# A change to a kernel

A Trainium2 kernel in raw Bass. Each change is traced through the code before it is run; then its result is given, and at the end why.

## The kernel

This version passes the check below. Parts that the changes do not touch are left out, as marked.

~~~python
import math
from contextlib import ExitStack
import numpy as np
import concourse.bass as bass
from concourse import mybir
F32 = mybir.dt.float32
BF16 = mybir.dt.bfloat16
F16 = mybir.dt.float16
I32 = mybir.dt.int32
ALU = mybir.AluOpType
ACT = mybir.ActivationFunctionType
AX = mybir.AxisListType.X
P = 128
MAGIC = 12582912.0
LOW = -1.0e38
PAD_LO = 128.0
LN_EPS = 1e-05
class Sizes:
    def __init__(self, x, dst, Wk, Wa, w_time):
        self.N, self.IN = x.shape
        self.E = dst.shape[0]
# ... lines 22 to 24 left out
        self.H = 4
# ... lines 26 to 29 left out
        self.NO = -(-self.N // P)
        self.LAST = self.N - (self.NO - 1) * P
        used = (self.N + self.T * (P - 1)) // P
        self.NBT = -(-used // (2 * self.B)) * 2
        self.NTT = self.NBT * self.B
        self.CN = self.N // P
        self.CE = self.E // P
        self.REST = self.E - self.CE * P
        self.SG = 16
        self.LN = self.SG // 2
        self.CT = -(-(self.CE + (self.REST > 0)) // (2 * self.SG)) * 2 * self.SG
# ... lines 41 to 46 stand in the diff
        self.NT2 = self.NB * 32
        self.VW = self.PROJ + 2 * self.TD
        self.FREE = self.NT - self.E // P
        self.KW = self.PROJ + self.TD
        self.TW = self.KW + self.DK + self.PROJ
        self.REC = 8
        self.ONE, self.OWN, self.LO, self.SRC, self.SLOT = 3, 4, 5, 6, 7
# ... lines 54 to 56 left out
        self.NOW = 3
        self.LATER = self.G - self.NOW
# ... lines 59 to 63 left out
    def link(ins):
        n[0] += 1
        ins.then_inc(sem, 1)
        eng.wait_ge(sem, base + n[0])
# ... lines 68 to 78 left out
    def pb(self, name, shape=(P, 512), dt=F32):
        return self.ctx.enter_context(self.nc.psum_tensor(f"{self.tag}_{name}", list(shape), dt))
# ... lines 81 to 122 left out
def group_nodes(nc, k, S, ntype, slots, w, *params):
    T, NO, CN, NTT, N = S.T, S.NO, S.CN, S.NTT, S.N
# ... lines 125 to 127 left out
    with ExitStack() as ctx:
# ... lines 129 to 136 left out
        st = s.sb("st", [P, 6, T])
        sti = s.sb("sti", [P, T], I32)
# ... lines 139 to 166 left out
        def _(pool):
            last_slot = nc.gpsimd.to_reg(P * NTT - 1)
# ... lines 169 to 175 left out
            for c in range(NO):
                nc.gpsimd.indirect_dma_start(slots, bass.IndirectOffsetOnAxis(addr[:, c:c + 1], 0), ids[:, c:c + 1], None,
                                             bounds_check=last_slot, oob_is_err=False).then_inc(s_scat, 16)
# ... lines 179 to 189 left out
        def _(dve):
# ... lines 191 to 195 left out
            link(nc.vector.tensor_scalar(inval[:], ty[:], float(T), float(1 << 20), ALU.is_ge, ALU.mult))
# ... lines 197 to 203 left out
            link(nc.vector.tensor_copy(st[:, 0, :], place[:, :, NO - 1]))
            link(nc.vector.tensor_tensor(place[:], place[:], col[:], ALU.subtract))
            link(nc.vector.tensor_tensor(st[:, 1, :], st[:, 0, :], place[:, :, 0], ALU.subtract))
# ... lines 207 to 241 left out
def project(nc, k, S, x, w, table, joint):
    H, DK, PROJ, T, KC, B, NBT, N, IN = S.H, S.DK, S.PROJ, S.T, S.KC, S.B, S.NBT, S.N, S.IN
    TAIL = PROJ - (H - 1) * DK
    WN, QO = S.TW, S.KW
    RB = 4
    RK = 3
    with ExitStack() as ctx:
# ... lines 249 to 255 left out
        s_wq, s_clr, s_xT, s_xTc, s_p, s_kv, s_turn, s_dve, s_x = [
            s.sem(n) for n in ("wq", "clr", "xT", "xTc", "p", "kv", "turn", "dve", "x")]
        s_g = [s.sem(f"g{h}") for h in range(RB)]
        s_sc = [s.sem(f"sc{h}") for h in range(RK)]
        block = ctx.enter_context(nc.Block())
        @block.sync
        def _(sp):
            sp.dma_start(joint[:, S.OUT:], x).then_inc(s_x, 16)
            for h in range(RK):
                sp.wait_ge(s_sc[h], 16 * B * ((NBT + RK - 1 - h) // RK))
            sp.wait_ge(s_x, 16)
        @block.gpsimd
        def _(pool):
            last_node = nc.gpsimd.to_reg(N - 1)
            def gathers(n):
                if n >= RB:
                    pool.wait_ge(s_xT, 2 * (n - RB + 1))
                    pool.sem_inc(s_turn, 1)
# ... lines 274 to 280 left out
            pool.sem_inc(s_turn, 1)
            for n in range(RB - 1):
                gathers(n)
            for n in range(NBT):
                if n + RB - 1 < NBT:
                    gathers(n + RB - 1)
                for j in range(B):
                    pool.wait_ge(s_kv, n * B + j + 1)
                    pool.sem_inc(s_turn, 1)
                    nc.gpsimd.indirect_dma_start(table, bass.IndirectOffsetOnAxis(k.nodes[:, n * B + j:n * B + j + 1], 0), kv[n % RK][:, j, :], None,
                                                 bounds_check=last_node, oob_is_err=False).then_inc(s_sc[n % RK], 16)
        @block.tensor
        def _(pe):
# ... lines 294 to 305 left out
            for n in range(NBT):
# ... lines 307 to 309 left out
                for j in range(B):
# ... lines 311 to 314 left out
                    for c in range(KC):
                        last = nc.tensor.matmul(pP[j][:, 0:WN], xT[n % 2][:, j, c * P:(c + 1) * P],
                                                W[:].rearrange("p c t n -> p c (t n)")[:, c, bass.ds(types[j] * WN, WN)],
# ... lines 318 to 328 left out
        def _(dve):
            link, _ = chain(dve, s_dve)
            dve.wait_ge(s_w, 16 * (3 * KC + 3))
            for to, of in ((W, Wqr), (bias, bqr)):
# ... lines 333 to 340 left out
                if to is W:
# ... lines 342 to 344 left out
            for n in range(NBT):
                types = tile_types(nc, k, S, nc.vector, n)
                if n >= RK:
                    dve.wait_ge(s_sc[n % RK], 16 * B * (n // RK))
                for j in range(B):
                    dve.wait_ge(s_p, n * B + j + 1)
                    nc.vector.tensor_tensor(kv[n % RK][:, j, :], pP[j][:, 0:WN], flat[:, bass.ds(types[j] * WN, WN)], ALU.add).then_inc(s_kv, 1)
def one_hots(nc, S, k, oh_lo, oh_hi, piece, ramp_hi, par, col):
    for d in range(2):
        nc.vector.tensor_tensor(oh_lo[:, par, d], bc(piece[:, d, 0, bass.ds(col, S.SG)], 1, P), k.ramp16[:], ALU.is_equal)
        last = nc.vector.tensor_tensor(oh_hi[:, par, d], bc(piece[:, d, 1, bass.ds(col, S.SG)], 1, S.NO), ramp_hi[:], ALU.is_equal)
    return last
def sort_edges(nc, k, S, src, dst, edge_attr, recs, otile1, bys):
    CT, SG, NO = S.CT, S.SG, S.NO
    with ExitStack() as ctx:
# ... lines 360 to 373 left out
        place_edges(nc, k, S, recs, bys, tails, own, piece, inval, ln, ramp_hi, oh_lo, oh_hi, tri, sel, block4, base)
def count_owners(nc, k, S, src, dst, edge_attr, recs, otile1, tails, own, piece, inval, ln, ramp_hi, oh_lo, oh_hi, tri, sel, block4, base):
    CT, CE, REST, SG, NO, NT = S.CT, S.CE, S.REST, S.SG, S.NO, S.NT
# ... lines 377 to 380 left out
    with ExitStack() as ctx:
# ... lines 382 to 388 left out
        st = s.sb("st", [P, 5, NO])
        sti = s.sb("sti", [P, NO], I32)
# ... lines 391 to 397 left out
        s_in, s_ea, s_dve, s_c, s_oh, s_h, s_hc, s_o, s_oc, s_ot, s_rec, s_pad, s_prep = [
            s.sem(n) for n in ("in", "ea", "dve", "c", "oh", "h", "hc", "o", "oc", "ot", "rec", "pad", "prep")]
        block = ctx.enter_context(nc.Block())
        @block.sync
        def _(sp):
            sp.wait_ge(s_c, 1)
            for d, a in enumerate((dst, src)):
                sp.dma_start(raw[:, d, 0:CE], a[0:CE * P].rearrange("(p c) -> p c", p=P)).then_inc(s_in, 16)
                if REST:
                    sp.dma_start(raw[0:REST, d, CE:CE + 1], a[CE * P:].unsqueeze(1)).then_inc(s_in, 16)
            sp.wait_ge(s_c, 2)
            sp.dma_start(ea[:, 0:CE, :], edge_attr[0:CE * P, :].rearrange("(p c) f -> p c f", p=P)).then_inc(s_ea, 16)
            if REST:
                sp.dma_start(ea[0:REST, CE, :], edge_attr[CE * P:, :]).then_inc(s_ea, 16)
# ... lines 412 to 420 left out
        def _(act):
            act.wait_ge(s_ea, 32 if REST else 16)
# ... lines 423 to 440 left out
        def _(dve):
# ... lines 442 to 448 left out
            nc.vector.memset(padrec[:, :, S.LO:S.LO + 1], PAD_LO)
            nc.vector.memset(padrec[:, :, S.SLOT:S.SLOT + 1].bitcast(I32), 1 << 24).then_inc(s_rec, 1)
            link(nc.vector.tensor_scalar(st[:, 0, :], k.ramp[:, 0:NO], float(P), None, ALU.mult))
            link(nc.vector.tensor_copy(ramp_hi[:], bc(st[:, 0, :], 2, SG)))
            dve.wait_ge(s_in, 64 if REST else 32)
# ... lines 454 to 457 left out
            link(nc.vector.tensor_scalar(inval[:], own[:, 0, :], 100.0 * P, float(1 << 20), ALU.is_ge, ALU.mult))
            with dve.Fori(0, NG // 2) as i:
                for par in range(2):
                    dve.wait_ge(s_h, 2 * i + par)
                    one_hots(nc, S, k, oh_lo, oh_hi, piece, ramp_hi, par, (2 * i + par) * SG).then_inc(s_oh, 1)
            dve.wait_ge(s_h, NG + 1)
            for d in range(2):
                last = nc.vector.tensor_copy(hs[:, d].rearrange("p l o -> p (l o)"), pH[d][:, 0:LN * NO])
            link(last)
            nc.vector.tensor_reduce(tot[:], hs[:].rearrange("p d l o -> p d o l"), op=ALU.add, axis=AX).then_inc(s_hc, 1)
# ... lines 468 to 476 stand in the diff
                                                    op0=ALU.mult, op1=ALU.add))
                for n in range(1, LN):
                    link(nc.vector.tensor_tensor(base[:, d, n, :], base[:, d, n - 1, :], hs[:, d, n - 1, :], ALU.add))
                link(nc.vector.tensor_tensor(junk[:], st[:, 3, :], k.ident[:, 0:NO], ALU.mult))
                link(nc.vector.tensor_reduce(stc[:, d:d + 1], junk[:], op=ALU.add, axis=AX))
                dve.wait_ge(s_prep, 1)
                nc.vector.tensor_scalar(ge[:], ramp_ti[:], stc[0:NO, d:d + 1], None, ALU.is_ge).then_inc(s_oc, 1)
                if d:
                    link(nc.vector.tensor_scalar(tails[:], st[0:1, 2, :], -2.0, 0.0, ALU.add, ALU.max))
# ... lines 486 to 491 left out
        def _(pe):
# ... lines 493 to 495 left out
            with pe.Fori(0, NG // 2) as i:
# ... lines 497 to 512 left out
def place_edges(nc, k, S, recs, bys, tails, own, piece, inval, ln, ramp_hi, oh_lo, oh_hi, tri, sel, block4, base):
    CT, SG, NO, NT, REC, LN = S.CT, S.SG, S.NO, S.NT, S.REC, S.LN
# ... lines 515 to 517 left out
    with ExitStack() as ctx:
# ... lines 519 to 539 left out
        s_stage, s_oh, s_rowp, s_rows, s_tps, s_tlo, s_l, s_selr, s_addr, s_link, s_turn, s_rec, s_whole = [
            s.sem(n) for n in ("stage", "oh", "rowp", "rows", "tps", "tlo", "l", "selr", "addr", "link", "turn", "rec", "whole")]
# ... lines 542 to 547 left out
        def _(sp):
            rows_of = bys.rearrange("(p c) f -> p c f", p=P)
            sp.wait_ge(s_none, 2)
            sp.dma_start(rows_of[:, NT - S.FREE:NT, :], bc(none[:], 1, S.FREE)).then_inc(s_clear, 16)
            for o in range(0, NO, 7):
                n = min(7, NO - o)
                _, at = nc.values_load_multi_w_load_instructions(
                    tails[0:1, o:o + n], engines=[nc.sync.engine], min_val=0, max_val=NT - 2,
                    skip_runtime_bounds_check_because="an owner's last tiles")
                for i, c in enumerate(at):
                    sp.wait_ge(s_clear, 16 * (o + i + 1))
                    sp.dma_start(rows_of[:, bass.ds(c, 2), :], bc(none[:], 1, 2)).then_inc(s_clear, 16)
            sp.wait_ge(s_clear, 16 * (NO + 1))
        @block.scalar
        def _(act):
            def stage(g, par):
                nc.scalar.activation(own_g[:, par], own[:, :, bass.ds(g * SG, SG)], ACT.Copy)
                nc.scalar.activation(piece_g[:, par, 0:4 * SG].rearrange("p (d a t) -> p d a t", d=2, a=2), piece[:, :, :, bass.ds(g * SG, SG)], ACT.Copy).then_inc(s_stage, 1)
# ... lines 566 to 578 left out
            def body(g, par, i, more):
# ... lines 580 to 583 left out
                nc.scalar.activation(rec[:, par, :, 0:3], ln[:, bass.ds(g * SG, SG), :], ACT.Copy)
                nc.scalar.activation(rec[:, par, :, S.OWN], own[:, 0, bass.ds(g * SG, SG)], ACT.Copy)
                nc.scalar.activation(rec[:, par, :, S.LO], piece[:, 0, 0, bass.ds(g * SG, SG)], ACT.Copy)
                nc.scalar.activation(rec[:, par, :, S.SRC], own[:, 1, bass.ds(g * SG, SG)], ACT.Copy).then_inc(s_rec, 1)
# ... lines 588 to 647 left out
        def _(dve):
# ... lines 649 to 654 left out
            PER = 5
            def owner_rows(g, par):
                dve.wait_ge(s_rowp, g + 1)
                nc.vector.tensor_tensor(rows[:, par], bc(pR[0:64, 0, :], 1, 4), block4[:], ALU.mult).then_inc(s_rows, 1)
            def low_parts(d, n):
                dve.wait_ge(s_cur[d], n + 1)
                nc.vector.scalar_tensor_tensor(out=cur[:, d, 1, :], in0=pC[d][:, 0:LO], scalar=0.25, in1=cur[:, d, 0, :],
                                               op0=ALU.mult, op1=ALU.subtract).then_inc(s_low[d], 1)
# ... lines 663 to 666 left out
            def body(g, par, i, more):
                link, n_link = chain(dve, s_link, g * PER)
                for u in range(U):
                    d, half, n = u % 2, u // 2, U * g + u
                    for b in range(2):
                        dve.wait_ge(s_b[b], n + 1)
                        for t in range(4):
                            c = half * LN + 4 * b + t
                            last = nc.vector.scalar_tensor_tensor(
                                out=junk[:, b, t, :], in0=pB[b][:, t, :], scalar=own_g[:, par, d, c:c + 1], in1=tri[:],
                                op0=ALU.is_equal, op1=ALU.mult, accum_out=below[:, par, d, c:c + 1])
# ... lines 678 to 684 left out
                    nc.vector.tensor_tensor(prod[:, u % 2], pL[u % 2][:, 0:LO].rearrange("p (t o) -> p t o", t=LN),
                                            oh_hi[:, par, d, :, half * LN:(half + 1) * LN].rearrange("p o t -> p t o"),
                                            ALU.mult).then_inc(s_selr, 1)
# ... lines 688 to 692 left out
                link(nc.vector.scalar_tensor_tensor(out=slot_i[:], in0=found[:, par], scalar=4.0, in1=below[:, par], op0=ALU.mult, op1=ALU.add))
                nc.vector.tensor_scalar(slot_l[:], slot_i[:], P - 1, None, ALU.bitwise_and)
                link(nc.vector.tensor_scalar(slot_i[:], slot_i[:], 7, None, ALU.logical_shift_right))
                link(nc.vector.scalar_tensor_tensor(out=slot[:], in0=slot_l[:], scalar=float(NT), in1=slot_i[:], op0=ALU.mult, op1=ALU.add))
                dve.wait_ge(s_scat[par], i * (16 * SG))
                link(nc.vector.tensor_tensor(addr[:, par], slot[:], bc(inval[:, bass.ds(g * SG, SG)], 1, 2), ALU.add))
                nc.vector.tensor_copy(rec[:, par, :, S.SLOT].bitcast(I32), addr[:, par, 1, :]).then_inc(s_addr, 1)
                assert n_link[0] == PER, n_link
            in_turns(dve, NG, body)
        @block.gpsimd
        def _(pool):
            last_slot = nc.gpsimd.to_reg(P * NT - 1)
            def body(g, par, i, more):
                pool.wait_ge(s_rec, g + 1)
                pool.wait_ge(s_addr, g + 2)
                pool.sem_inc(s_turn, 1)
                for t in range(SG):
                    nc.gpsimd.indirect_dma_start(recs, bass.IndirectOffsetOnAxis(addr[:, par, 0, t:t + 1], 0),
                                                 rec[:, par, t, :], None, bounds_check=last_slot,
# ... lines 712 to 715 left out
def angle_table(nc, k, S, s, w_time, b_time, blk):
    G, TD, REC = S.G, S.TD, S.REC
# ... lines 718 to 734 left out
    def _(dve):
        link, _ = chain(dve, s_dve)
        link(nc.vector.memset(blk[:], 0.0))
        dve.wait_ge(s_w, 32)
        link(nc.vector.tensor_scalar(wb[:, 0:2 * TD], wb[:, 0:2 * TD], 1.0 / (2 * math.pi), None, ALU.mult))
        nc.vector.tensor_scalar(bq[:].rearrange("p (a b) -> p a b", a=3), bc(wb[:, TD:2 * TD], 1, 3), 0.25, None, ALU.add).then_inc(s_blk, 1)
def ring(j, size):
    return j % size
def turn_of(i, j, size, period):
# ... lines 744 to 750 stand in the diff
    QT = DK - TD
    F3 = 3 * TD
    HG = G // 2
    XT = HG * F3
    RW = TD + S.TW + TD
    RQ = TD + S.KW
    R = 3
    PER = 12
    TAIL = NS - NS // PER * PER
    NOW = S.NOW
    assert TAIL >= 4
    with ExitStack() as ctx:
# ... lines 763 to 767 left out
        row = [s.sb(f"row{n}", [P, G, RW]) for n in range(R)]
        kc = [s.sb(f"kc{n}", [P, G, DK + KE]) for n in range(2)]
        pb = [s.sb(f"pb{n}", [P, G, RC]) for n in range(R)]
# ... lines 771 to 774 left out
        oh = s.sb("oh", [P, P, G], BF16)
# ... lines 776 to 782 left out
        pU = [pX[:, 0:XT].rearrange("p (t f) -> p t f", f=F3), s.pb("pU", [P, HG, F3])[:]]
        (s_tab, s_oh, s_ot, s_otc, s_gat, s_ev, s_own, s_att, s_dve, s_sco, s_clr, s_turn, s_lob, s_of, s_lt, s_ltc, s_sin, s_sinv, s_q) = [
            s.sem(n) for n in ("tab", "oh", "ot", "otc", "gat", "ev", "own", "att", "dve", "sco", "clr", "turn", "lob", "of",
                               "lt", "ltc", "sin", "sinv", "q")]
        s_u, s_tu, s_fr, s_as = [[s.sem(f"{n}{h}") for h in range(2)] for n in ("u", "tu", "fr", "as")]
        s_row, s_v, s_mid, s_fwd = [[s.sem(f"{n}{h}") for h in range(R)] for n in ("row", "v", "mid", "fwd")]
# ... lines 789 to 792 left out
        def rounds(eng, step):
            with eng.Fori(0, NS // PER) as i:
                for j in range(PER):
                    step(PER * i + j, i, j, 4)
            for j in range(TAIL):
                step(NS - TAIL + j, NS // PER, j, TAIL - 1 - j)
        @block.sync
        def _(sp):
            def records(n, j):
                q = ring(j, 4)
                sp.dma_start(rec[q][:], recs_v[:, bass.ds(n * G, G), :]).then_inc(s_rec[q], 16)
# ... lines 804 to 811 left out
            def step(n, i, j, left):
                h, q = ring(j, 2), ring(j, R)
                if left >= 4:
                    sp.wait_ge(s_own, n + 1)
                    records(n + 4, j + 4)
                sp.wait_ge(s_sinv, n + 1)
                sp.dma_start(spill[:, bass.ds(n * G, G), :], row[q][:, :, 0:2 * TD + PROJ]).then_inc(s_v[q], 16)
                sp.wait_ge(s_att, n + 1)
                sp.dma_start(runs[:, bass.ds(n * G, G), :], at[h][:]).then_inc(s_as[h], 16)
                sp.wait_ge(s_sco, n + 1)
                sp.dma_start(mid[:, bass.ds(n * G + NOW, S.LATER), :], pb[q][:, NOW:G, :]).then_inc(s_mid[q], 16)
            rounds(sp, step)
            for h in range(2):
                sp.wait_ge(s_as[h], 16 * (NS // 2))
            for q in range(R):
                sp.wait_ge(s_v[q], 16 * (-(-(NS - q) // R)))
                sp.wait_ge(s_mid[q], 16 * (-(-(NS - q) // R)))
        @block.gpsimd
        def _(pool):
            last_slot = nc.gpsimd.to_reg(P * S.NT - 1)
            def gathers(n, i, j):
                q = ring(j, R)
                pool.wait_ge(s_of, n + 1)
                pool.wait_ge(s_v[q], 16 * turn_of(i, j, R, PER))
                pool.sem_inc(s_turn, 1)
                for t in range(G):
                    nc.gpsimd.indirect_dma_start(row[q][:, t, TD:TD + S.TW], None, table,
                                                 bass.IndirectOffsetOnAxis(of[q][:, t:t + 1], 0)).then_inc(s_row[q], 16)
            def scatters(n, q):
                pool.wait_ge(s_sco, n + 1)
                pool.sem_inc(s_turn, 1)
                for t in range(NOW):
                    forward(nc, S, pb[q], t, bys, last_slot).then_inc(s_fwd[q], 16)
            def step(n, i, j, left):
                if left >= 2:
                    pool.wait_ge(s_sco, n)
                    gathers(n + 2, i, j + 2)
                scatters(n, ring(j, R))
            gathers(0, 0, 0)
            gathers(1, 0, 1)
            rounds(pool, step)
            for q in range(R):
                pool.wait_ge(s_fwd[q], 16 * NOW * (-(-(NS - q) // R)))
        @block.scalar
        def _(act):
            def lows(n, i, j):
                q = ring(j, 4)
                act.wait_ge(s_rec[q], 16 * (turn_of(i, j, 4, PER) + 1))
                act.wait_ge(s_oh, n - 1 if not isinstance(n, int) else max(n - 1, 0))
                nc.scalar.activation(lob[ring(j, 2)][:], rec[q][:, :, S.LO], ACT.Copy).then_inc(s_lob, 1)
            def sources(n, i, j):
                q = ring(j, R)
                act.wait_ge(s_row[q], 16 * G * turn_of(i, j, R, PER))
                nc.scalar.activation(of[q][:], rec[ring(j, 4)][:, :, S.SRC], ACT.Copy).then_inc(s_of, 1)
            def owners(n, i, j):
                h, q, r = ring(j, 2), ring(j, 4), ring(j, R)
                act.wait_ge(s_mid[r], 16 * turn_of(i, j, R, PER))
                act.wait_ge(s_fwd[r], 16 * NOW * turn_of(i, j, R, PER))
                act.wait_ge(s_as[h], 16 * turn_of(i, j, 2, PER))
# ... lines 871 to 873 left out
            def whole_turns(n):
                act.wait_ge(s_sinv, n)
                for u in range(2):
                    act.wait_ge(s_u[u], n + 1)
                    act.wait_ge(s_fr[u], n)
                    nc.scalar.activation(frac[:, u * HG:(u + 1) * HG, :], pU[u], ACT.Copy, bias=MAGIC).then_inc(s_tu[u], 1)
# ... lines 880 to 897 left out
            def cosines(n, i, j):
                h, q = ring(j, 2), ring(j, R)
                r = row[q]
# ... lines 901 to 903 left out
                act.wait_ge(s_row[q], 16 * G * (turn_of(i, j, R, PER) + 1))
# ... lines 905 to 907 left out
            def step(n, i, j, left):
                if left >= 1:
                    whole_turns(n + 1)
                    owners(n + 1, i, j + 1)
                    gathered(n + 1, j + 1)
                if left >= 3:
                    lows(n + 3, i, j + 3)
                    sources(n + 3, i, j + 3)
                if left >= 2:
                    transposed(n + 2, j + 2)
                if left >= 1:
                    cosines(n + 1, i, j + 1)
                    queries(n + 1, j + 1)
# ... lines 921 to 934 left out
        def _(pe):
            def transposes(n, i, j):
# ... lines 937 to 939 left out
                pe.wait_ge(s_rec[q], 16 * (turn_of(i, j, 4, PER) + 1))
# ... lines 941 to 951 left out
            def gathers(n, j):
                _, tiles = nc.values_load_multi_w_load_instructions(
# ... lines 954 to 964 left out
            def step(n, i, j, left):
                if left >= 1:
                    angles(n + 1)
                    gathers(n + 1, j + 1)
                if left >= 2:
                    transposes(n + 2, i, j + 2)
# ... lines 971 to 977 left out
        def _(dve):
# ... lines 979 to 981 left out
            def own_one_hots(n, j):
# ... lines 983 to 985 left out
                nc.vector.tensor_tensor(oh[:], bc(lob[h][:], 1, P), k.ramp16[:, :, 0:G], ALU.is_equal).then_inc(s_oh, 1)
            def parts_of_turns(n):
                dve.wait_ge(s_sinv, n)
                for u in range(2):
                    dve.wait_ge(s_tu[u], n + 1)
                    part = frac[:, u * HG:(u + 1) * HG, :]
                    nc.vector.scalar_tensor_tensor(out=part, in0=part, scalar=MAGIC, in1=pU[u],
                                                   op0=ALU.subtract, op1=ALU.subtract).then_inc(s_fr[u], 1)
            def step(n, i, j, left):
                h, q = ring(j, 2), ring(j, R)
                link, n_link = chain(dve, s_dve, n * 3)
                if left >= 2:
                    own_one_hots(n + 2, j + 2)
                if left >= 1:
                    parts_of_turns(n + 1)
                c = kc[h]
                rq = row[q][:, :, RQ:RQ + DK]
                re = row[q][:, :, RW - TD:RW]
                rk = row[q][:, :, RQ + DK:RW].rearrange("p t (h f) -> p t h f", h=H)
                ck = c[:, :, DK:DK + KE].rearrange("p t (h f) -> p t h f", h=H)
                dve.wait_ge(s_sin, n + 1)
                dve.wait_ge(s_own, n + 1)
                dve.wait_ge(s_ev, (n + 1) * G)
                nc.vector.tensor_copy(pQ[1][:, :, 0:QT], rq[:, :, 0:QT])
                nc.vector.tensor_tensor(pQ[1][:, :, QT:DK], rq[:, :, QT:DK], re, ALU.add)
                dve.wait_ge(s_q, n + 1)
                link(nc.vector.tensor_tensor(pQ[0][:, :, QT:DK], pQ[0][:, :, QT:DK], c[:, :, DK + PROJ:DK + KE], ALU.add))
                link(nc.vector.tensor_tensor(rk, rk, bc(pQ[0][:], 2, H), ALU.mult))
                nc.vector.tensor_reduce(at[h][:, :, 0:H], rk, op=ALU.add, axis=AX).then_inc(s_att, 1)
                link(nc.vector.tensor_tensor(ck, ck, bc(pQ[1][:], 2, H), ALU.mult))
                nc.vector.tensor_reduce(pb[q][:, :, S.SC:S.SC + H], ck, op=ALU.add, axis=AX).then_inc(s_sco, 1)
                assert n_link[0] == 3
# ... lines 1018 to 1020 left out
            rounds(dve, step)
def forward(nc, S, pb, t, bys, last_slot):
    return nc.gpsimd.indirect_dma_start(bys, bass.IndirectOffsetOnAxis(pb[:, t, S.SLOTC:S.SLOTC + 1].bitcast(I32), 0), pb[:, t, :], None,
                                        bounds_check=last_slot, oob_is_err=False)
def softmax(nc, k, S, d, att_d, keys, alpha_d, mid=None, bys=None):
    TP, SPn, H, NT2 = S.TP, S.SP, S.H, S.NT2
    C = TP * P
    SCALE = 1.0 / math.sqrt(S.DK)
    with ExitStack() as ctx:
# ... lines 1030 to 1033 left out
        key = s.sb("key", [SPn, C + 2])
# ... lines 1035 to 1043 left out
        pF = s.pb("pF")
        s_in, s_a, s_dve, s_sub, s_exp, s_c, s_t, s_e, s_f, s_k, s_x = [
            s.sem(n) for n in ("in", "a", "dve", "sub", "exp", "c", "t", "e", "f", "k", "x")]
        if bys is not None:
            s_turn = s.sem("turn")
            pb = [s.sb(f"pb{n}", [P, S.LATER, S.RC]) for n in range(8)]
            s_pb, s_sc = [[s.sem(f"{n}{j}") for j in range(8)] for n in ("pb", "sc")]
# ... lines 1051 to 1054 left out
        def _(sp):
            kv = keys.rearrange("t e -> (t e)")
            sp.wait_ge(s_k, 1)
            sp.dma_start(key[:, 1:C + 1], kv[0:SPn * C].rearrange("(p c) -> p c", p=SPn)).then_inc(s_in, 16)
            if SPn > 1:
                with nc.allow_non_contiguous_dma(reason="one word of each partition"):
                    sp.dma_start(key[1:SPn, 0:1], kv[0:SPn * C].rearrange("(p c) -> p c", p=SPn)[0:SPn - 1, C - 1:C]).then_inc(s_in, 16)
                    sp.dma_start(key[0:SPn - 1, C + 1:C + 2], kv[0:SPn * C].rearrange("(p c) -> p c", p=SPn)[1:SPn, 0:1]).then_inc(s_in, 16)
# ... lines 1063 to 1077 left out
        def _(pe):
# ... lines 1079 to 1081 left out
            for n in range(2):
# ... lines 1083 to 1086 left out
                nc.tensor.transpose(pF[0:SPn, 0:H], src, k.ident[0:H, 0:H]).then_inc(s_f, 1)
        @block.gpsimd
        def _(pool):
            if bys is not None:
                last_slot = nc.gpsimd.to_reg(P * S.NT - 1)
                for n in range(S.AHEAD):
                    pool.wait_ge(s_pb[n % 8], 16 * (n // 8 + 1))
                    pool.sem_inc(s_turn, 1)
                    for t in range(S.LATER):
                        forward(nc, S, pb[n % 8], t, bys, last_slot).then_inc(s_sc[n % 8], 16)
                for n in range(8):
                    pool.wait_ge(s_sc[n], 16 * S.LATER * (S.AHEAD // 8))
        @block.scalar
        def _(act):
            if bys is not None:
                for n in range(S.AHEAD):
                    if n >= 8:
                        act.wait_ge(s_sc[n % 8], 16 * S.LATER * (n // 8))
                    nc.scalar.dma_start(pb[n % 8][:], mid[:, n * S.G + S.NOW:(n + 1) * S.G, :]).then_inc(s_pb[n % 8], 16)
# ... lines 1106 to 1109 left out
        def _(dve):
            link, _ = chain(dve, s_dve)
            link(nc.vector.memset(zero[:], 0.0))
            link(nc.vector.memset(key[:, 0:1], -2.0))
            nc.vector.memset(key[:, C + 1:C + 2], -2.0).then_inc(s_k, 1)
            dve.wait_ge(s_in, 16 * NIN)
            link(nc.vector.tensor_tensor(run[:], key[:, 1:C + 2], key[:, 0:C + 1], ALU.is_equal))
            link(nc.vector.tensor_scalar(low[:], run[:, 0:C], -LOW, LOW, ALU.mult, ALU.add))
            link(nc.vector.tensor_scalar(stop[:], run[:, 1:C + 1], -1.0, 1.0, ALU.mult, ALU.add))
# ... lines 1119 to 1124 left out
            def scans(n, back, data0, src, dst, form, first, op0, op1):
# ... lines 1126 to 1136 left out
                link(nc.vector.tensor_copy(cin[:], pF[0:SPn, 0:H]))
# ... lines 1138 to 1140 left out
            def last_of_run(n):
                for h in range(H):
                    last = nc.vector.tensor_tensor(m[:, h, :], m[:, h, :], stop[:], ALU.mult)
                link(last)
                scans(n, True, run[:, 1:C + 1], m, v, 1, 0.0, ALU.mult, ALU.add)
            scans(0, False, low[:], a, m, 0, LOW, ALU.add, ALU.max)
            last_of_run(1)
# ... lines 1148 to 1158 stand in the diff
    pK = [s.pb(f"pK{n}", [P, 4, P]) for n in range(2)]
    s_r, s_dve, s_sp, s_key, s_t, s_c, s_kt, s_kc, s_o = [s.sem(n) for n in ("r", "dve", "sp", "key", "t", "c", "kt", "kc", "o")]
    block = s.ctx.enter_context(nc.Block())
    loads = [list(range(b, min(b + 4, NB))) for b in range(0, NB, 4)]
    keyed = [list(range(b, min(b + 4, NK))) for b in range(0, NK, 4)]
    def width(n):
        return min(P, NB * 32 - n * P)
# ... lines 1166 to 1172 stand in the diff
                sp.dma_start(keys[b * P:b * P + width(b), :], keyT[0:width(b), b, :]).then_inc(s_o, 16)
        v = att_d.rearrange("(b t) h e -> (t h) b e", t=32)
        for n, bs in enumerate(loads):
            sp.wait_ge(s_c, n + 1)
            sp.dma_start(v[:, bs[0]:bs[0] + len(bs), :], attT[:, bs[0]:bs[0] + len(bs), :]).then_inc(s_o, 16)
        sp.wait_ge(s_o, 16 * (NK + len(loads)))
    @block.vector
    def _(dve):
        if load is not None:
            dve.wait_ge(s_r, 16)
# ... lines 1183 to 1195 stand in the diff
        for n, bs in enumerate(keyed):
            if n >= 2:
                pe.wait_ge(s_kc, n - 1)
            for j, b in enumerate(bs):
                last = nc.tensor.transpose(pK[n % 2][0:width(b), j, :], key[:, b * P:b * P + width(b)], k.ident[:])
            last.then_inc(s_kt, 1)
        pe.wait_ge(s_sp, 1)
        for n, bs in enumerate(loads):
            if n >= 2:
                pe.wait_ge(s_c, n - 1)
            for j, b in enumerate(bs):
                last = nc.tensor.transpose(pA[n % 2][:, j, :], att[:, b * 32:(b + 1) * 32, :].rearrange("p t h -> p (t h)"), k.ident[:])
# ... lines 1208 to 1218 left out
def weights(nc, k, S, d, alpha_d, al, tiles=None, of=None):
    NB, H = S.NB, S.H
    with ExitStack() as ctx2:
        s2 = Scope(nc, ctx2, f"al{d}")
        alT = s2.sb("alT", [P, NB, P])
        s_i, s_t, s_c, s_o = s2.sem("i"), s2.sem("t"), s2.sem("c"), s2.sem("o")
        pA = [s2.pb(f"pA{n}", [P, 4, P]) for n in range(2)]
        block = ctx2.enter_context(nc.Block())
        loads = [list(range(b, min(b + 4, NB))) for b in range(0, NB, 4)]
        @block.sync
        def _(sp):
            sp.dma_start(alT[:], alpha_d.rearrange("(b t) h e -> (t h) b e", t=32)).then_inc(s_i, 16)
            if tiles is not None:
                sp.dma_start(tiles[:], of).then_inc(s_o, 16)
# ... lines 1233 to 1240 left out
                    last = nc.tensor.transpose(pA[n % 2][:, j, :], alT[:, b, :], k.ident[:])
                last.then_inc(s_t, 1)
        @block.scalar
        def _(act):
            for n, bs in enumerate(loads):
                act.wait_ge(s_t, n + 1)
                nc.scalar.activation(al[:, bs[0] * 32:(bs[-1] + 1) * 32, :].rearrange("p t h -> p (t h)"),
# ... lines 1248 to 1269 stand in the diff
        s_turn = s2.sem("turn")
        s_f = s2.sem("f")
        pF = [s2.pb(f"pF{n}", [P, G, H]) for n in range(4)]
    def rounds(eng, step):
# ... lines 1274 to 1293 stand in the diff
                r = row[j][:, WT:G, head:head + H * DK].rearrange("p t (h f) -> p t h f", h=H)
                nc.gpsimd.tensor_tensor(r, r, bc(al[:, bass.ds(n * G + WT, G - WT), :], 3, DK), ALU.mult).then_inc(s_wp, 1)
            rounds(pool, step)
    @block.sync
    def _(sp):
# ... lines 1299 to 1311 stand in the diff
        else:
            def step(n, j, i, left):
                if left >= 4:
                    sp.wait_ge(s_p, (n + 2) * HG)
                    load(nc.sync, n + 4, j)
            rounds(sp, step)
    @block.tensor
    def _(pe):
        def step(n, j, i, left):
            h = j % 2
            pe.wait_ge(s_oh, n + 1)
            pe.wait_ge(s_w, n + 1)
            pe.wait_ge(s_al, n + 1)
# ... lines 1325 to 1335 stand in the diff
    def _(act):
        def step(n, j, i, left):
            h = j % 2
            nc.scalar.activation(neg[h][:], k.lo[:, bass.ds(n * G, G)], ACT.Copy, scale=-1.0).then_inc(s_neg, 1)
            if bys is not None:
                nc.scalar.activation(pF[j][:], al[:, bass.ds(n * G, G), :], ACT.Copy).then_inc(s_f, 1)
            nc.scalar.activation(row[j][:, :, VW:AW], al[:, bass.ds(n * G, G), :], ACT.Copy).then_inc(s_al, 1)
            act.wait_ge(s_neg, n + 1)
            for t in range(G):
                last = nc.scalar.activation(off[:, t, :], k.ramp[:], ACT.Abs, bias=neg[h][:, t:t + 1])
            last.then_inc(s_off, 1)
            act.wait_ge(s_off, n + 1)
            act.wait_ge(s_p, n * HG)
            if bys is not None and left >= 2:
                load(nc.scalar, n + 2, (j + 2) % 4)
            nc.scalar.activation(oh[h][:], off[:], ACT.Relu, bias=1.0, scale=-1.0).then_inc(s_oh, 1)
        rounds(act, step)
# ... lines 1353 to 1359 stand in the diff
            if bys is not None:
                dve.wait_ge(s_f, n + 1)
                factor = pF[j][:]
            else:
                factor = al[:, bass.ds(n * G, WT), :]
            nc.vector.tensor_tensor(r, r, bc(factor, 3, DK), ALU.mult).then_inc(s_w, 1)
        def add(n, j):
            _, tiles = nc.values_load_multi_w_load_instructions(
                k.otile[d][0:1, bass.ds(n * G, G)], engines=[nc.vector.engine], min_val=0, max_val=NO - 1,
# ... lines 1369 to 1384 stand in the diff
        link(nc.vector.reciprocal(den[:], den[:]))
        for h in range(H):
            part = sums[:, :, head + h * DK:head + (h + 1) * DK]
            last = nc.vector.tensor_tensor(part, part, bc(den[:, :, h], 2, DK), ALU.mult)
        if d:
            link(last)
            e0 = 0 if head else H * DK
            old = k.acc0[:].rearrange("p (o f) -> p o f", f=AW)
            for a, b, w in ((head, k.head0, H * DK), (e0, 0 if k.head0 else H * DK, VW - H * DK)):
                nc.vector.tensor_tensor(sums[:, :, a:a + w], sums[:, :, a:a + w], old[:, :, b:b + w], ALU.add)
def store_sums(nc, k, S, total, joint, W, Wa):
    OUT, NO, N, OC = S.OUT, S.NO, S.N, S.OC
    AW = S.VW + S.H
    t = total[:].rearrange("p (o f) -> p o f", f=AW)
# ... lines 1399 to 1420 left out
def output(nc, k, S, W, joint, ba, gamma, beta, out):
    T, OUT, IN, B, NBT, N, OC = S.T, S.OUT, S.IN, S.B, S.NBT, S.N, S.OC
    RB = 4
    with ExitStack() as ctx:
# ... lines 1425 to 1427 left out
        row = [s.sb(f"row{n}", [P, B, OUT + IN]) for n in range(RB)]
# ... lines 1429 to 1434 left out
        total = s.sb("total", [P, 2, B])
# ... lines 1436 to 1442 left out
        s_par, s_b, s_clr, s_aT, s_aTc, s_p, s_y, s_z, s_link, s_m1, s_m2, s_q1, s_q2, s_var, s_root, s_turn = [
            s.sem(n) for n in ("par", "b", "clr", "aT", "aTc", "p", "y", "z", "link", "m1", "m2", "q1", "q2", "var", "root", "turn")]
        s_g = [s.sem(f"g{n}") for n in range(RB)]
        s_sc = [s.sem(f"sc{h}") for h in range(2)]
        block = ctx.enter_context(nc.Block())
        @block.sync
        def _(sp):
# ... lines 1450 to 1452 left out
            for h in range(2):
                sp.wait_ge(s_sc[h], 16 * B * ((NBT + 1 - h) // 2))
        @block.gpsimd
        def _(pool):
            last_node = nc.gpsimd.to_reg(N - 1)
            def gathers(n):
                if n >= RB:
                    pool.wait_ge(s_z, n - RB + 1)
                    pool.sem_inc(s_turn, 1)
                for j in range(B):
                    nc.gpsimd.indirect_dma_start(row[n % RB][:, j, :], None, joint,
                                                 bass.IndirectOffsetOnAxis(k.nodes[:, n * B + j:n * B + j + 1], 0),
                                                 bounds_check=last_node, oob_is_err=False).then_inc(s_g[n % RB], 16)
            for r in row:
                nc.gpsimd.memset(r[:], 0.0).then_inc(s_clr, 1)
            pool.wait_ge(s_clr, RB)
            pool.sem_inc(s_turn, 1)
            for n in range(RB - 1):
                gathers(n)
            for n in range(NBT):
# ... lines 1473 to 1475 left out
                pool.sem_inc(s_turn, 1)
                for j in range(B):
                    nc.gpsimd.indirect_dma_start(out, bass.IndirectOffsetOnAxis(k.nodes[:, n * B + j:n * B + j + 1], 0), z[n % 2][:, j, :], None,
                                                 bounds_check=last_node, oob_is_err=False).then_inc(s_sc[n % 2], 16)
        @block.tensor
        def _(pe):
            flat = bias[:].rearrange("p t n -> p (t n)")
            def transposes(n):
# ... lines 1484 to 1487 left out
                for j in range(B):
                    for c in range(OC):
                        last = nc.tensor.transpose(pT[h][j // 2][:, j % 2, c * P:(c + 1) * P], row[n % RB][:, j, c * P:(c + 1) * P], k.ident[:])
# ... lines 1491 to 1494 left out
            for n in range(NBT):
# ... lines 1496 to 1501 left out
                for j in range(B):
                    if j % 2 == 0:
                        pe.wait_ge(s_aTc, 2 * n + j // 2 + 1)
                    for c in range(OC):
                        nc.tensor.matmul(pP[h][j // 2][:, j % 2, :], aT[h][:, j, c * P:(c + 1) * P],
                                         W.rearrange("p c t n -> p c (t n)")[:, c, bass.ds(types[j] * IN, IN)],
                                         start=(c == 0), stop=False)
                    nc.tensor.matmul(pP[h][j // 2][:, j % 2, :], k.ones[0:1, :], flat[:, bass.ds(types[j] * IN, IN)],
# ... lines 1510 to 1537 left out
        def _(dve):
# ... lines 1539 to 1542 left out
            for m in range(NBT + 1):
                n = m - 1
                if n >= 0:
                    nc.vector.tensor_scalar(mean[:, 1, :], total[:, 1, :], -1.0 / IN, None, ALU.mult).then_inc(s_m2, 1)
                if m < NBT:
# ... lines 1548 to 1555 left out
                    nc.vector.tensor_scalar(mean[:, 0, :], total[:, 0, :], -1.0 / IN, None, ALU.mult).then_inc(s_m1, 1)
# ... lines 1557 to 1568 left out
                nc.vector.tensor_scalar(var[:], dev[:], 1.0 / IN, LN_EPS, ALU.mult, ALU.add).then_inc(s_var, 1)
                dve.wait_ge(s_root, m + 1)
                link(nc.vector.reciprocal(inv[:], root[:]))
                if n >= 0:
                    if n >= 2:
                        dve.wait_ge(s_sc[n % 2], 16 * B * (n // 2))
# ... lines 1575 to 1585 left out
def gnn_resnorm(nc, x, src, dst, edge_attr_5, node_type_19, Wk, bk, Wq, bq, Wv, bv, Wa, ba, gamma, beta, w_time, b_time, out):
    Scope.held = []
    S = Sizes(x, dst, Wk, Wa, w_time)
# ... lines 1589 to 1593 left out
    mid = nc.dram_tensor("mid", [P, S.NT, S.RC], F32, kind="Internal").ap()
    bys = nc.dram_tensor("bys", [P * S.NT, S.RC], F32, kind="Internal").ap()
# ... lines 1596 to 1598 left out
    att = [nc.dram_tensor(f"att{d}", [S.NT2, S.H, P], F32, kind="Internal").ap() for d in range(2)]
    alpha = [nc.dram_tensor(f"alpha{d}", [S.NT2, S.H, P], F32, kind="Internal").ap() for d in range(2)]
    with ExitStack() as ctx:
# ... lines 1602 to 1623 left out
        with ExitStack() as ctx2:
            s2 = Scope(nc, ctx2, "edge")
# ... lines 1626 to 1630 left out
            AW = S.VW + S.H
            k.lo = s2.sb("lo", [P, S.NT], BF16)
            k.head0 = S.TD
            bys_v = bys.rearrange("(p c) f -> p c f", p=P)
            with ExitStack() as ctx3:
                crd = Scope(nc, ctx3, "runs0").sb("crd", [P, S.NT, S.H + 1])
# ... lines 1637 to 1640 left out
            with ExitStack() as ctx3:
                crd = Scope(nc, ctx3, "runs1").sb("crd", [P, S.NT, S.H + 1])
# ... lines 1643 to 1681 left out
~~~

## The check

Each version is built for the chip and then run in the instruction-level simulator with its race detector on. The run must end, and the outputs must be finite and agree with the reference within bounds. A version can fail by a data race, a semaphore race, a deadlock, NaN or inf, wrong values, a read of memory that it has not written, or a refusal by the build. The simulator fills memory that was never written with NaN and refuses most reads of bytes that still belong to an earlier tile.

## Change 1, to the kernel above

~~~diff
--- before.py
+++ after.py
@@ -41,6 +41,7 @@
         used = (self.E + self.NO * (2 * P - 1)) // (2 * P) * 2
         self.G = 8
         self.NT = -(-used // (2 * self.G)) * 2 * self.G
+        self.NT0 = -(-((self.E + self.NO * (P - 1)) // P) // (2 * self.G)) * 2 * self.G
         self.TP = -(-used // P)
         self.SP = -(-used // self.TP)
         self.NB = -(-max(self.NT, self.SP * self.TP) // 32)
@@ -468,9 +469,9 @@
             for d in range(2):
                 dve.wait_ge(s_o, d + 1)
                 link(nc.vector.tensor_copy(st[:, 4, :], pO[1][:, 0:NO]))
-                link(nc.vector.tensor_scalar(sti[:], st[:, 4, :], float(2 * P - 1), None, ALU.add))
-                link(nc.vector.tensor_scalar(sti[:], sti[:], 8, None, ALU.logical_shift_right))
-                link(nc.vector.tensor_scalar(st[:, 1, :], sti[:], 2.0, None, ALU.mult))
+                link(nc.vector.tensor_scalar(sti[:], st[:, 4, :], float((1 + d) * P - 1), None, ALU.add))
+                link(nc.vector.tensor_scalar(sti[:], sti[:], 7 + d, None, ALU.logical_shift_right))
+                link(nc.vector.tensor_scalar(st[:, 1, :], sti[:], float(1 + d), None, ALU.mult))
                 link(nc.vector.tensor_tensor_scan(st[:, 2, :], st[:, 1, :], zero[:, 0:NO], 0.0, ALU.add, ALU.add))
                 link(nc.vector.tensor_tensor(st[:, 3, :], st[:, 2, :], st[:, 1, :], ALU.subtract))
                 link(nc.vector.scalar_tensor_tensor(out=base[:, d, 0, :], in0=st[:, 3, :], scalar=float(P), in1=pO[0][:, 0:NO],
@@ -744,7 +745,7 @@
     return (period // size) * i + j // size
 def exchange(nc, k, S, w_time, b_time, table, recs, spill, mid, runs, bys):
     NT, G, DK, PROJ, TD, H, NO, N, RC, REC = S.NT, S.G, S.DK, S.PROJ, S.TD, S.H, S.NO, S.N, S.RC, S.REC
-    NS = NT // G
+    NS = S.NT0 // G
     GW = 2 * PROJ + DK
     KE = PROJ + TD
     VK = 2 * PROJ
@@ -1148,11 +1149,12 @@
             for h in range(H):
                 nc.vector.tensor_tensor(a[:, h, :], a[:, h, :], v[:, h, :], ALU.subtract).then_inc(s_sub, 1)
 def to_runs(nc, k, S, s, d, crd, keys, att_d, load=None):
-    NT, H, NB = S.NT, S.H, S.NB
+    NT, H, NB = S.NT if d else S.NT0, S.H, S.NB
     NK = -(-NB * 32 // P)
     att = s.sb("att", [P, NB * 32, H])
     key = s.sb("key", [P, NB * 32])
     lo_i = s.sb("lo_i", [P, NT], I32)
+    lo = k.lo[:, 0:NT]
     keyT = s.sb("keyT", [P, NK, P])
     attT = s.sb("attT", [P, NB, P])
     pA = [s.pb(f"pA{n}", [P, 4, P]) for n in range(2)]
@@ -1166,7 +1168,7 @@
     @block.sync
     def _(sp):
         if load is not None:
-            sp.dma_start(crd[:], load).then_inc(s_r, 16)
+            sp.dma_start(crd[:, 0:NT, :], load[:, 0:NT, :]).then_inc(s_r, 16)
         for n, bs in enumerate(keyed):
             sp.wait_ge(s_kc, n + 1)
             for b in bs:
@@ -1183,13 +1185,13 @@
         if NB * 32 > NT:
             nc.vector.memset(key[:, NT:NB * 32], -1.0)
             nc.vector.memset(att[:, NT:NB * 32, :], 0.0)
-        nc.vector.tensor_copy(key[:, 0:NT], crd[:, :, H]).then_inc(s_key, 1)
-        nc.vector.tensor_copy(att[:, 0:NT, :], crd[:, :, 0:H]).then_inc(s_sp, 1)
+        nc.vector.tensor_copy(key[:, 0:NT], crd[:, 0:NT, H]).then_inc(s_key, 1)
+        nc.vector.tensor_copy(att[:, 0:NT, :], crd[:, 0:NT, 0:H]).then_inc(s_sp, 1)
         link, _ = chain(dve, s_dve)
-        link(nc.vector.tensor_copy(lo_i[:], crd[:, :, H]))
+        link(nc.vector.tensor_copy(lo_i[:], crd[:, 0:NT, H]))
         link(nc.vector.tensor_scalar(lo_i[:], lo_i[:], P - 1, None, ALU.bitwise_and))
-        link(nc.vector.tensor_scalar(k.lo[:], crd[:, :, H], 0.0, PAD_LO, ALU.is_lt, ALU.mult))
-        nc.vector.tensor_tensor(k.lo[:], k.lo[:], lo_i[:], ALU.add)
+        link(nc.vector.tensor_scalar(lo, crd[:, 0:NT, H], 0.0, PAD_LO, ALU.is_lt, ALU.mult))
+        nc.vector.tensor_tensor(lo, lo, lo_i[:], ALU.add)
     @block.tensor
     def _(pe):
         pe.wait_ge(s_key, 1)
@@ -1248,22 +1250,24 @@
                                      pA[n % 2][:, 0:len(bs), :].rearrange("p b e -> p (b e)"), ACT.Copy).then_inc(s_c, 1)
 def aggregate(nc, k, S, s2, d, rows_v, head, al, total, crd=None, mid=None, bys=None):
     NT, G, DK, H, VW, NO = S.NT, S.G, S.DK, S.H, S.VW, S.NO
-    NS = NT // G
+    NS = (NT if d else S.NT0) // G
     AW = VW + H
-    HG = G // 2
+    PER = 2 if d else 1
+    HG = G // PER
     row = [s2.sb(f"row{n}", [P, G, AW]) for n in range(4)]
     WT = G if bys is not None else G - 2
     oh = [s2.sb(f"oh{n}", [P, G, P]) for n in range(2)]
     off = s2.sb("off", [P, G, P])
     neg = [s2.sb(f"neg{n}", [P, G]) for n in range(2)]
     den = s2.sb("den", [P, NO, H])
-    SETS = 1 if bys is not None else 2
-    pS = [s2.pb(f"pS{n}") for n in range(SETS * HG)]
+    BANKS = 4 if bys is not None else 8
+    pS = [s2.pb(f"pS{n}") for n in range(BANKS)]
     s_v = [s2.sem(f"v{n}") for n in range(4)]
     s_w, s_p, s_add, s_oh, s_neg, s_off, s_den, s_al, s_x = [s2.sem(n) for n in ("w", "p", "add", "oh", "neg", "off", "den", "al", "x")]
     s_wp = s2.sem("wp")
     block = s2.ctx.enter_context(nc.Block())
     SKIP = S.AHEAD if bys is not None else 0
+    ROUNDS, REST = (NS - SKIP) // 4, (NS - SKIP) % 4
     if bys is not None:
         pb = [s2.sb(f"pb{n}", [P, S.LATER, S.RC]) for n in range(4)]
         s_pb, s_sc = [[s2.sem(f"{n}{j}") for j in range(4)] for n in ("pb", "sc")]
@@ -1274,20 +1278,25 @@
         with eng.Fori(0, NS // 4 - 1) as i:
             for j in range(4):
                 step(4 * i + j, j, i, 4)
-        for j in range(4):
-            step(NS - 4 + j, j, NS // 4 - 1, 3 - j)
+        last = 4 + NS % 4
+        for j in range(last):
+            step(NS - last + j, j % 4, NS // 4 - 1 + j // 4, last - 1 - j)
     def load(eng, n, j):
         eng.dma_start(row[j][:, :, 0:VW], rows_v[:, bass.ds(n * G, G), 0:VW]).then_inc(s_v[j], 16)
     @block.gpsimd
     def _(pool):
         if bys is not None:
             last_slot = nc.gpsimd.to_reg(P * S.NT - 1)
-            with pool.Fori(0, (NS - SKIP) // 4) as i:
+            def send(j, i):
+                pool.wait_ge(s_pb[j], 16 * (i + 1))
+                pool.sem_inc(s_turn, 1)
+                for t in range(S.LATER):
+                    forward(nc, S, pb[j], t, bys, last_slot).then_inc(s_sc[j], 16)
+            with pool.Fori(0, ROUNDS) as i:
                 for j in range(4):
-                    pool.wait_ge(s_pb[j], 16 * (i + 1))
-                    pool.sem_inc(s_turn, 1)
-                    for t in range(S.LATER):
-                        forward(nc, S, pb[j], t, bys, last_slot).then_inc(s_sc[j], 16)
+                    send(j, i)
+            for j in range(REST):
+                send(j, ROUNDS)
         else:
             def step(n, j, i, left):
                 pool.wait_ge(s_v[j], 16 * (i + 1))
@@ -1299,13 +1308,17 @@
         for n in range(2 if bys is not None else 4):
             load(nc.sync, n, n)
         if bys is not None:
-            with sp.Fori(0, (NS - SKIP) // 4) as i:
+            def fetch(n, j, i):
+                sp.wait_ge(s_sc[j], 16 * S.LATER * i)
+                sp.dma_start(pb[j][:], mid[:, bass.ds((n + SKIP) * G + S.NOW, S.LATER), :]).then_inc(s_pb[j], 16)
+            with sp.Fori(0, ROUNDS) as i:
                 for j in range(4):
-                    sp.wait_ge(s_sc[j], 16 * S.LATER * i)
-                    sp.dma_start(pb[j][:], mid[:, bass.ds((4 * i + j + SKIP) * G + S.NOW, S.LATER), :]).then_inc(s_pb[j], 16)
+                    fetch(4 * i + j, j, i)
+            for j in range(REST):
+                fetch(4 * ROUNDS + j, j, ROUNDS)
             v = bys.rearrange("(p c) f -> p c f", p=P)
             for j in range(4):
-                sp.wait_ge(s_sc[j], 16 * S.LATER * ((NS - SKIP) // 4))
+                sp.wait_ge(s_sc[j], 16 * S.LATER * (ROUNDS + (j < REST)))
             for a in range(0, NT, NT // 8):
                 sp.dma_start(crd[:, a:a + NT // 8, :], v[:, a:a + NT // 8, S.SC:S.SC + H + 1]).then_inc(s_x, 16)
             sp.wait_ge(s_x, 16 * 8)
@@ -1325,11 +1338,11 @@
             if bys is None:
                 pe.wait_ge(s_wp, n + 1)
             for t in range(G):
-                if t % 2 == 0:
-                    pe.wait_ge(s_add, n * HG + t // 2 + 1)
-                last = nc.tensor.matmul(pS[j % SETS * HG + t // 2][:, 0:AW], oh[h][:, t, :], row[j][:, t, :],
-                                        start=(t % 2 == 0), stop=(t % 2 == 1))
-                if t % 2:
+                if t % PER == 0:
+                    pe.wait_ge(s_add, n * HG + t // PER + 1)
+                last = nc.tensor.matmul(pS[(j * HG + t // PER) % BANKS][:, 0:AW], oh[h][:, t, :], row[j][:, t, :],
+                                        start=(t % PER == 0), stop=(t % PER == PER - 1))
+                if t % PER == PER - 1:
                     last.then_inc(s_p, 1)
         rounds(pe, step)
     @block.scalar
@@ -1353,7 +1366,7 @@
     @block.vector
     def _(dve):
         nc.vector.memset(den[:], 0.0).then_inc(s_p, HG)
-        nc.vector.memset(total[:], 0.0).then_inc(s_add, SETS * HG)
+        nc.vector.memset(total[:], 0.0).then_inc(s_add, BANKS)
         def weigh(n, j, i):
             dve.wait_ge(s_v[j], 16 * (i + 1))
             r = row[j][:, 0:WT, head:head + H * DK].rearrange("p t (h f) -> p t h f", h=H)
@@ -1369,16 +1382,16 @@
                 skip_runtime_bounds_check_because="an owner's tile")
             for q in range(HG):
                 dve.wait_ge(s_p, (n + 1) * HG + q + 1)
-                dve.wait_ge(s_add, n * HG + SETS * HG + q)
-                o = total[:, bass.ds(tiles[2 * q] * AW, AW)]
-                nc.vector.tensor_tensor(o, o, pS[j % SETS * HG + q][:, 0:AW], ALU.add).then_inc(s_add, 1)
+                dve.wait_ge(s_add, n * HG + BANKS + q)
+                o = total[:, bass.ds(tiles[PER * q] * AW, AW)]
+                nc.vector.tensor_tensor(o, o, pS[(j * HG + q) % BANKS][:, 0:AW], ALU.add).then_inc(s_add, 1)
         def step(n, j, i, left):
             if left >= 1:
                 weigh(n + 1, (j + 1) % 4, i + (j == 3))
             add(n, j)
         weigh(0, 0, 0)
         rounds(dve, step)
-        dve.wait_ge(s_add, NS * HG + SETS * HG)
+        dve.wait_ge(s_add, NS * HG + BANKS)
         link, _ = chain(dve, s_den)
         sums = total[:].rearrange("p (o f) -> p o f", f=AW)
         link(nc.vector.tensor_scalar(den[:], sums[:, :, VW:AW], 1e-16, None, ALU.add))
~~~

### Trace

1. Hunks in order.
 - `Sizes`: adds `NT0`, a column count for direction 0.
 - `count_owners`: for d=0, owner runs round up to 128 slots instead of 256 (`sti`, `st[:,1]`).
 - `exchange`: `NS = S.NT0 // G`.
 - `to_runs`: `NT` becomes `NT0` for d=0; `crd`, `load`, `k.lo`, `key` and `att` are sliced.
 - `aggregate`: `NS` by direction, `PER` 1 or 2, `HG` 8 or 4, `BANKS` 4 or 8, plus `ROUNDS`/`REST`.
 - `rounds`: a tail of `4 + NS % 4`.
 - Pool and sync: `send` and `fetch`, with remainders.
 - PE and DVE: bank index, `s_add`, `s_p` and `tiles[PER*q]`.

2. Is `NT0` large enough? Each owner needs ceil(c/128) tiles. Their sum is at most floor((E + NO*127)/128), and `NT0` rounds that up to 16. The old `used` is an even count built from 255 per owner and is no smaller in effect, so `NT0 <= NT`. Every d=0 slot therefore lies in a column below `NT0`.

3. Rounding arithmetic. For d=0 and c=129: 129+127=256, shifted by 7 gives 2, times 1.0 gives 2 tiles. For d=1: 129+255=384, shifted by 8 gives 1, times 2.0 gives 2 tiles. `sti` stays int32 before the shift, and each step is linked. `tails` is computed under `if d:` from `st[0:1, 2, :]`, so it still holds the d=1 ends in pairs. `ge` compares tile numbers with starts, which does not need even starts.

4. `exchange`. `NS` is even, since `NT0` is a multiple of 16 and G is 8. That keeps `s_as[h]` at `16 * (NS // 2)`. The other final waits use `-(-(NS - q) // R)`, right for any NS. `assert TAIL >= 4` needs NS mod 12 to be 4 to 11. N and E are not printed, so the residue cannot be formed; this is an open build risk. The old aggregate tail needed the old NS to be a multiple of 4. The new `NS % 4` code suggests NS mod 4 can be 2, so residues 4, 6, 8 and 10 pass while 0 and 2 would not.

5. Does the query gather in `exchange` assume pairs of equal owners? `dve.wait_ge(s_ev, (n + 1) * G)` shows G events a step, one per tile. The matmul lines themselves are left out, so nothing printed shows a pair assumption.

6. `to_runs`, d=0. The load writes `crd[:, 0:NT0, :]`, and every read is of `crd[:, 0:NT, ...]` with the same NT. `runs` is written for n < NS, which is columns below `NT0`. `key` and `att` above NT0 are set by the memsets up to `NB*32`. `s_key` and `s_sp` ride on later instructions of the same in-order DVE queue, so PE transposes see those columns written. For d=1, NT is `S.NT` and `load` may be None; `crd` is then filled by the sync loop `range(0, NT, NT // 8)`, where NT in `aggregate` is still `S.NT`. `k.lo` above NT0 is unwritten in direction 0, but ACT reads `bass.ds(n * G, G)` only for n < NS. Direction 1 rewrites the whole of it.

7. PSUM space. With `bys`: 4 `pS` and 4 `pF`, eight banks as before. Without: 8 `pS`. The printed `bys` code belongs to the pass that forwards records to direction 1, and the sizes agree with d=0.

8. Bank hand-off, d=0, HG=8, BANKS=4. Tile number m = 8n+t uses bank `(8j+t) % 4 = t % 4`. The memset raises `s_add` to 4. PE waits `s_add >= 8n+t+1 = m+1`; add m-4 leaves exactly 4+(m-3) = m+1. For m=0 to 3 the memset suffices; m=4 needs 5, which is add 0. At n=5, t=2, m=42 needs 43, which is add 38 on the same bank 2. So PE never writes a bank that DVE still reads, the collision that the Trainium skill's PSUM page warns of.

9. DVE side. `s_p` starts at 8. `(n + 1) * HG + q + 1 = 8+m+1` is matmul m finished. `n * HG + BANKS + q = 4+m` means all adds before m finished, so two consecutive tiles of one owner do not race on `total`. For PER=1 each matmul has start and stop both true and increments. `tiles[q]` has q up to 7 and eight values are loaded. The last wait, `NS*8+4`, equals the total. For d=1 the index `(4j+q) % 8` equals the old `j % 2 * 4 + q`.

10. Does PE waiting inside its own step form a cycle? PE step n, tile 4 needs add(n, 0). DVE runs `weigh(n + 1)` first, which needs `pF` from ACT step n+1 and the load of row n+1. ACT issued that load in step n-1, or sync did at start. ACT reaches step n+1 after step n, whose `s_p >= 8n` means PE step n-2 finished (8+8(n-1)). Its last tile needs add(n-2) tile 3, which precedes weigh(n+1) on DVE. Every dependence goes backwards, so the question closes.

11. Reuse of `row`, `oh` and `pF`. ACT's `s_p >= 8n` proves step n-2 done; the load goes to slot (n+2)%4, last used by n-2. `oh[n%2]` was also last read by n-2. The `al` columns of slot n%4 and `pF[n%4]` were last used by n-4, already proved done by ACT step n-1.

12. `rounds` with NS=4a+2: the loop covers 4(a-1) steps and `last`=6, starting at n=4a-4, a multiple of 4. For j=4: slot 0, i=a, so `weigh` wants `s_v[0] >= 16*(a+1)`; slot 0 loads are n=0,4,…,4a, which is a+1. `weigh(n + 1, (j + 1) % 4, i + (j == 3))` receives the reduced j. ACT loads n+2 while left>=2, the last being NS-1. With NS%4=0 the old schedule returns.

13. `fetch`/`send`, REST=2: sync waits `s_sc[j] >= 16*LATER*ROUNDS`, then loads; pool waits `s_pb[j] >= 16*(ROUNDS+1)`; the final wait is ROUNDS plus 1 for j<2. Each count matches its increments. Reads of `mid` run from SKIP*G to NS*G, all written by `exchange`. The definition of `AHEAD` is left out; it must stay at most the new NS.

14. Weighing: the riskiest new access is the four-bank rotation at eight tiles a step, closed by `pe.wait_ge(s_add, n * HG + t // PER + 1)`. What remains is the tail assertion, unseen per-tile gathers and `AHEAD`; none shows a fault in printed lines. The forecast is a pass.

Verdict before the run: it passes the check (chance of passing: 77 in 100).

### Result

The version passed the check. It also gave the right result on a Trainium2 chip.

## Why change 1 passed

A near version failed with a data race:

~~~text
PsumBankConflict: PSUM bank conflict (core 0): PE WRITE(sum0_pS1) and the earlier DVE READ(sum0_pS1) both use PSUM bank 1, partitions 0-31, and nothing orders them: the earlier instruction is DVE instruction #8046 and engine PE is only synchronized with DVE instructions through #8045.
Prior Instruction I-12981 : DVE TensorTensor wait:S[sum0_f]>=R[DVE_tmp_12978] out=[dt.float32@sum0_row1_set+32:[[2080, 128], [260, 8], [1, 224]]] in=[dt.float32@sum0_row1_set+32:[[2080, 128], [260, 8], [1, 224]], dt.float32@sum0_pS1_set+320:[[512, 128], [1, 32], [0, 56]]] op=AluOpType.mult  update:S[sum0_w]++1
[cut]
~~~

From that version to this one (the hunks that bear on the fault; one other is left out):

~~~diff
--- before.py
+++ after.py
@@ -1261,6 +1261,6 @@
     neg = [s2.sb(f"neg{n}", [P, G]) for n in range(2)]
     den = s2.sb("den", [P, NO, H])
-    SETS = 1 if bys is not None else 2
-    pS = [s2.pb(f"pS{n}") for n in range(SETS * HG)]
+    BANKS = 4 if bys is not None else 8
+    pS = [s2.pb(f"pS{n}") for n in range(BANKS)]
     s_v = [s2.sem(f"v{n}") for n in range(4)]
     s_w, s_p, s_add, s_oh, s_neg, s_off, s_den, s_al, s_x = [s2.sem(n) for n in ("w", "p", "add", "oh", "neg", "off", "den", "al", "x")]
@@ -1274,5 +1274,5 @@
         s_turn = s2.sem("turn")
         s_f = s2.sem("f")
-        pF = [pS[n][:, 320:320 + G * H].rearrange("p (t h) -> p t h", h=H) for n in range(4)]
+        pF = [s2.pb(f"pF{n}", [P, G, H]) for n in range(4)]
     def rounds(eng, step):
         with eng.Fori(0, NS // 4 - 1) as i:
@@ -1341,5 +1341,5 @@
                 if t % PER == 0:
                     pe.wait_ge(s_add, n * HG + t // PER + 1)
-                last = nc.tensor.matmul(pS[j % SETS * HG + t // PER][:, 0:AW], oh[h][:, t, :], row[j][:, t, :],
+                last = nc.tensor.matmul(pS[(j * HG + t // PER) % BANKS][:, 0:AW], oh[h][:, t, :], row[j][:, t, :],
                                         start=(t % PER == 0), stop=(t % PER == PER - 1))
                 if t % PER == PER - 1:
@@ -1367,5 +1367,5 @@
     def _(dve):
         nc.vector.memset(den[:], 0.0).then_inc(s_p, HG)
-        nc.vector.memset(total[:], 0.0).then_inc(s_add, SETS * HG)
+        nc.vector.memset(total[:], 0.0).then_inc(s_add, BANKS)
         def weigh(n, j, i):
             dve.wait_ge(s_v[j], 16 * (i + 1))
@@ -1383,7 +1383,7 @@
             for q in range(HG):
                 dve.wait_ge(s_p, (n + 1) * HG + q + 1)
-                dve.wait_ge(s_add, n * HG + SETS * HG + q)
+                dve.wait_ge(s_add, n * HG + BANKS + q)
                 o = total[:, bass.ds(tiles[PER * q] * AW, AW)]
-                nc.vector.tensor_tensor(o, o, pS[j % SETS * HG + q][:, 0:AW], ALU.add).then_inc(s_add, 1)
+                nc.vector.tensor_tensor(o, o, pS[(j * HG + q) % BANKS][:, 0:AW], ALU.add).then_inc(s_add, 1)
         def step(n, j, i, left):
             if left >= 1:
~~~

The riskiest place is PSUM in direction 0: eight single-tile sums per step with only eight banks. `BANKS = 4` leaves four for `pS`, and `pF = [s2.pb(f"pF{n}", [P, G, H]) for n in range(4)]` keeps the factors in four others. A `pS` bank is shared only by PE and the adding DVE. `pe.wait_ge(s_add, n * HG + t // PER + 1)`, against a memset worth 4, makes tile m wait for add m-4, the last reader of that bank.

The near version had eight `pS` banks and placed `pF` at columns 320 and up of the first four. The memset raised `s_add` by 8, so all of PE's step 0 was open after `weigh(0)`. `weigh(1)` reads `sum0_pS1+320` while tile 1 writes that bank. PE waits only `s_w >= 1`; the read itself makes `s_w` 2. That fits "only synchronized with DVE instructions through #8045" and reader #8046; that these are `weigh(0)` and `weigh(1)` is likely, since the index is a register.

The rule, from the Trainium skill's PSUM page and the message: two engines on one bank and quadrant must be ordered, even at disjoint columns. The starting kernel also had separate `pF` banks.

The trace in hindsight. The forecast was right. Steps 8 and 11 decided it, with the bank count of step 7: tile 42 needs `s_add` 43, reached by add 38 on bank 2, and `pF` of step n was last used by n-4. Step 5 rested on left-out gather lines, and steps 4 and 13 left the residue of NS modulo 12 and the size of `AHEAD` open. The pass settles that the tail assertion holds and that neither the gathers nor `AHEAD` breaks the run at the tested sizes; other sizes are not run.

To carry over. When a change doubles the PSUM sums per step, list every tensor in each bank, and check that the producer's wait covers the last reader of the whole bank, including small operands parked in unused columns.
